# A change to a kernel

A Trainium2 kernel in raw Bass. Each change is traced through the code before it is run; then its result is given, and at the end why.

## The inputs

From the reference program:

~~~python
kernel_name = 'mk_flamingo_gated_d1_seqx_r2_4cf26c'
~~~

The reference program's inputs, by name, type and shape:

~~~text
x: float32 [8, 512, 512]
ctx_1024: float32 [8, 512, 512]
mask_BxS2_bf0: bool [8, 512]
g_xattn: float32 [1]
g_ffn: float32 [1]
L0_xattn_Wq: float32 [512, 512]
L0_xattn_bq: float32 [512]
L0_xattn_Wk: float32 [512, 512]
L0_xattn_bk: float32 [512]
L0_xattn_Wv: float32 [512, 512]
L0_xattn_bv: float32 [512]
L0_xattn_Wo: float32 [512, 512]
L0_xattn_bo: float32 [512]
L0_xattn_rel_bias: float32 [16, 127]
L0_ffn_w_ln1: float32 [512]
L0_ffn_Wq: float32 [512, 1024]
L0_ffn_Wkva: float32 [512, 96]
L0_ffn_Wkvb: float32 [64, 512]
L0_ffn_Wo: float32 [1024, 512]
L0_ffn_w_ln2: float32 [512]
L0_ffn_Wgate: float32 [512, 8]
L0_ffn_expert_bias: float32 [8]
L0_ffn_Wg: float32 [8, 512, 256]
L0_ffn_Wu: float32 [8, 512, 256]
L0_ffn_Wd: float32 [8, 256, 512]
L0_ffn_sWg: float32 [1, 512, 256]
L0_ffn_sWu: float32 [1, 512, 256]
L0_ffn_sWd: float32 [1, 256, 512]
~~~

## The kernel

This version passes the check below. Parts that the changes do not touch are left out, as marked.

~~~python
from contextlib import ExitStack
import numpy as np
import concourse.bass as bass
from concourse import mybir
F32 = mybir.dt.float32
F16 = mybir.dt.float16
U8 = mybir.dt.uint8
I32 = mybir.dt.int32
ALU = mybir.AluOpType
ACT = mybir.ActivationFunctionType
AX_X = mybir.AxisListType.X
P = 128
B = 8
S = 512
D = 512
NT = S // P
NK = D // P
H = 16
DH = 32
# ... lines 20 to 22 left out
R = 64
E = 8
I = 256
# ... lines 26 to 38 left out
def pass_a(nc, x, ctxt, maskb, g_gate, wq, bq, wk, bk, wv, bv, wo, bo, strips, ident, x1, mask_rows, qk_rows):
    with ExitStack() as ctx:
# ... lines 41 to 43 left out
        def sem(name):
            used.append(ctx.enter_context(nc.semaphore("a_" + name)))
            return used[-1]
# ... lines 47 to 137 left out
        def before(kind, b, count=lambda j: True):
# ... lines 139 to 152 left out
        def _(sp):
# ... lines 154 to 163 left out
            def stack(kind, b, of, g, part):
# ... lines 165 to 170 left out
                if part:
                    rows = mask_rows.rearrange("(b h) n -> b h n", h=H)
                    sp.dma_start(k_stack[3 * DH:3 * DH + 1, g * HG:(g + 1) * HG, :],
                                 rows[bass.ds(of * 1, 1), g * HG:(g + 1) * HG, :]).then_inc(stacked[g], 16)
# ... lines 175 to 546 left out
                                c = (g * HG + hh) * DH
                                last = mm(out_bank[hh * DH:(hh + 1) * DH, i * P:(i + 1) * P], v[:, j, c:c + DH],
                                          turned[:, quad % 2, hh, j, :], start=(j == 0), stop=(j == NT - 1),
                                          tile_position=(0, hh * DH))
                        last.then_inc(summed, 1)
            pe.wait_ge(idn_loaded, 16)
            pe.wait_ge(ones_set, 2)
            for job in rounds["first"]:
                if job[0] in (CT, XT):
                    transposes("first", 0, job)
                else:
                    if job == (Q, 0):
                        pe.wait_ge(b_split, 3)
                        pe.wait_ge(w_split, 4)
                        pe.wait_ge(left, 2 * NT)
                    product("first", 0, job)
            with pe.Fori(0, B - 1) as b:
                body("steady", b)
            body("last", B - 1)
    return used
def pass_b(nc, x1, w_norm, wq, wkva, wkvb, wo, cos_sin, swap, causal, ident, z1, x_sorted, qk_rows, used):
    with ExitStack() as ctx:
        def sb(name, shape, dt=F32):
            return ctx.enter_context(nc.sbuf_tensor("b_" + name, shape, dt))
        def sem(name):
            return ctx.enter_context(nc.semaphore("b_" + name))
        bank = [ctx.enter_context(nc.psum_tensor(f"b_bank{i}", [P, 512], F32)) for i in range(8)]
        score_bank, turn_bank, out_bank, job_bank = bank[0:2], bank[2:4], bank[4], bank[5:8]
        RING = len(job_bank)
        KR = slice(R, R + DH)
        wq_hi = sb("wq_hi", [P, NK, 2 * D], F16)
        wq_lo = sb("wq_lo", [P, NK, 2 * D], F16)
        wa_hi = sb("wa_hi", [P, NK, R + DH], F16)
        wa_lo = sb("wa_lo", [P, NK, R + DH], F16)
        wb_hi = sb("wb_hi", [P, D], F16)
        wb_lo = sb("wb_lo", [P, D], F16)
        wo_hi = sb("wo_hi", [P, NG, D], F16)
        wo_lo = sb("wo_lo", [P, NG, D], F16)
        wn = sb("wn", [P, NK])
        idn = sb("idn", [P, P])
        swp = sb("swp", [P, P], F16)
        rot = sb("rot", [P, 4, S])
        tri = sb("tri", [P, STRIP])
        q_stack = sb("q_stack", [P, H, S], F16)
        k_stack = sb("k_stack", [P, H, S], F16)
        k_stack2 = sb("k_stack2", [P, H, S], F16)
        zi = sb("zi", [P, NT, D])
        zn = sb("zn", [P, NT, D])
        zo = sb("zo", [P, NT, D])
        hn = sb("hn", [P, NT, D])
        ht_hi = sb("ht_hi", [P, NK, S], F16)
        ht_lo = sb("ht_lo", [P, NK, S], F16)
        o_hi = sb("o_hi", [P, NG, S], F16)
        o_lo = sb("o_lo", [P, NG, S], F16)
        lat_hi = sb("lat_hi", [P, S], F16)
        lat_lo = sb("lat_lo", [P, S], F16)
        kr_hi = sb("kr_hi", [R + DH, S], F16)
        kr_lo = sb("kr_lo", [R + DH, S], F16)
        kn_hi = sb("kn_hi", [P, S], F16)
        kn_lo = sb("kn_lo", [P, S], F16)
        qn_hi = sb("qn_hi", [P, S], F16)
        qn_lo = sb("qn_lo", [P, S], F16)
        qu_hi = sb("qu_hi", [P, S], F16)
        qu_lo = sb("qu_lo", [P, S], F16)
        qr_hi = sb("qr_hi", [P, S], F16)
        qr_lo = sb("qr_lo", [P, S], F16)
        rc = sb("rc", [P, S])
        rs = sb("rs", [P, S])
        v = sb("v", [P, NT, D])
        prob = sb("prob", [P, 4, S])
        turned = sb("turned", [P, 2, HG, NT, P])
        stage = turned[:].rearrange("p s h j q -> p s (h j q)")
        normal = sb("normal", [P, S])
        stats = sb("stats", [P, NT, 6])
        mv = sb("mv", [P, NT, 2])
        small = sb("small", [P, NT, 6])
        power = sb("power", [P, 1])
        low = sb("low", [P, 8])
        zero = sb("zero", [P, D])
        den = sb("den", [P, 2, NT * HG])
# ... lines 627 to 633 stand in the diff
        rot_cos, rot_sum, rot_hi, rot_lo = sem("rot_cos"), sem("rot_sum"), sem("rot_hi"), sem("rot_lo")
        k_stacked = [sem(f"k_stacked{g}") for g in range(NG)]
        qn_stacked = [sem(f"qn_stacked{g}") for g in range(NG)]
        qr_stacked = [sem(f"qr_stacked{g}") for g in range(NG)]
        z1_stored = [sem(f"z1_stored{i}") for i in range(NT)]
        kn_kept, qn_kept, qr_kept = sem("kn_kept"), sem("qn_kept"), sem("qr_kept")
        zero_set, zeroed = sem("zero_set"), sem("zeroed")
        scored, biased, exped, turned_done = sem("scored"), sem("biased"), sem("exped"), sem("turned_done")
        kept_act, kept_dve = sem("kept_act"), sem("kept_dve")
        summed, recip_done, normed = sem("summed"), sem("recip_done"), sem("normed")
        o_hi_done, o_lo_done = sem("o_hi_done"), sem("o_lo_done")
        QUADS = UNITS // HG
        GS = NT * HG
        LAG, TAIL = 3, 6
        NS = 6
        STK_K, STK_Q = 16 * 6, 16 * 2
        scale_nope = 1.0 / (WS * 8.0)
        DVE_KEEPS = [n for n in range(UNITS) if n % 2]
        def kept_upto(eng, b, low, high):
            for kept, mine in ((kept_act, [n for n in range(UNITS) if n not in DVE_KEEPS]), (kept_dve, DVE_KEEPS)):
                if any(low <= n <= high for n in mine):
                    eng.wait_ge(kept, b * len(mine) + sum(n <= high for n in mine))
        HT, LAT, KSW, K, V, QN, QR, QSW, SP, O = "ht", "lat", "kswap", "k", "v", "qn", "qr", "qswap", "spread", "o"
        G3 = NG - 1
        own = [((K, G3), 1), ((QN, G3), 5), ((QR, G3), 9), ((QSW, G3), 12)]
        ahead = [((HT, 0), 11), ((HT, 1), 12), ((HT, 2), 14), ((HT, 3), 15),
                 ((LAT, 0), GS + 5), ((KSW, 0), GS + 8), ((QN, 0), GS + 9), ((K, 0), GS + 10), ((QR, 0), GS + 14),
                 ((QSW, 0), 2 * GS + 1)]
        for g in range(1, NG - 1):
            at = GS * (g + 1)
            ahead += [((K, g), at + 4), ((QN, g), at + 8), ((QR, g), at + 12), ((QSW, g), at + 15)]
        own += [((SP, g), GS * (g + 1) + 3 - (g == G3)) for g in range(NG)]
        ahead += [((V, 0), UNITS), ((V, 1), UNITS + 3), ((V, 2), UNITS + 6), ((V, 3), UNITS + 7)]
        own += [((O, t), UNITS + 8 + t) for t in range(NT)]
        order = sorted(own + ahead, key=lambda j: j[1])
        rounds = {
            "first": [(HT, k) for k in range(NK)] + [(LAT, 0), (KSW, 0)]
                     + [(m, g) for g in range(NG - 1) for m in (K, QN, QR, QSW)] + [(V, t) for t in range(NT)],
            "steady": [j for j, _ in order],
            "last": [j for j, _ in sorted(own, key=lambda j: j[1])],
        }
        ends = {j: s for j, s in order}
        STEPS = max(ends.values()) + 1
        split_kinds = (HT, LAT, K, QN, QR)
        turns = {"first": ["k"] + list(range(NG - 1)), "steady": [G3, "k"] + list(range(NG - 1)), "last": [G3]}
        turn_step = {r: ends[(KSW, 0) if r == "k" else (QSW, r)] + 4 for r in turns["steady"]}
        def before(kind, b, count=lambda j: True):
            n = {k: sum(count(j) for j in r) for k, r in rounds.items()}
            return 0 if kind == "first" else n["first"] + n["steady"] * b
        def upto(kind, b, job):
            return before(kind, b) + rounds[kind].index(job) + 1
        def split_upto(kind, b, job):
            is_split = lambda j: j[0] in split_kinds
            r = rounds[kind]
            return before(kind, b, is_split) + sum(is_split(j) for j in r[:r.index(job) + 1])
        def turns_upto(kind, b, r):
            first = 0 if kind == "first" else len(turns["first"]) + len(turns["steady"]) * b
            return first + turns[kind].index(r) + 1
        def bank_of(kind, job):
            return job_bank[rounds[kind].index(job) % RING]
        def ended(kind, step):
            return [j for j in rounds[kind] if ends[j] == step]
        def batch_of(kind, b, g):
            return 0 if kind == "first" else b if g == G3 else b + 1
        def reuse(eng, kind, b, g, kept):
            if g > 0 or kind != "first":
                eng.wait_ge(kept, batch_of(kind, b, g) * (32 * NG) + 32 * g)
        loads = [(wa_hi[:], wa_lo[:], wkva.rearrange("(k p) n -> p k n", p=P), P, NK, R + DH),
                 (wb_hi[0:R, :], wb_lo[0:R, :], wkvb, R, 1, D),
                 (wq_hi[:, :, 0:D], wq_lo[:, :, 0:D], wq[:, 0:D].rearrange("(k p) n -> p k n", p=P), P, NK, D),
                 (wq_hi[:, :, D:2 * D], wq_lo[:, :, D:2 * D], wq[:, D:2 * D].rearrange("(k p) n -> p k n", p=P), P, NK, D),
                 (wo_hi[:], wo_lo[:], wo.rearrange("(g p) n -> p g n", p=P), P, NG, D)]
        def staged(n):
            _, _, src, rows, k, w = loads[n]
            a = stage[0:rows, n % 2, 0:k * w]
            return a.rearrange("p (k n) -> p k n", k=k) if len(src.shape) == 3 else a
        block = ctx.enter_context(nc.Block())
        @block.sync
        def _(sp):
            def keep(src, of, g, kind, kept):
                for low in range(2):
                    sp.dma_start(qk_rows[bass.ds(of * NG + g, 1), kind, low].rearrange("a p n -> p (a n)"), src[low][:]).then_inc(kept, 16)
            def rows(stack, row, of, g, kind, low, stacked):
                sp.dma_start(stack[row * DH:(row + 1) * DH, g * HG:(g + 1) * HG, :],
                             qk_rows[bass.ds(of * NG + g, 1), kind, low].rearrange("a (h p) n -> p (a h) n", p=DH)).then_inc(stacked[g], 16)
            def stack(kind, b, g):
                of = batch_of(kind, b, g)
                if g == 0:
                    sp.wait_ge(rot_lo, turns_upto(kind, b, "k"))
                    sp.nop(nofuse=True)
                sp.wait_ge(left, upto(kind, b, (K, g)))
                keep((kn_hi, kn_lo), of, g, 0, kn_kept)
                for to, row, src in ((k_stack, 1, kr_hi), (k_stack, 3, kr_hi), (k_stack2, 1, kr_lo)):
                    sp.dma_start(to[row * DH:(row + 1) * DH, g * HG:(g + 1) * HG, :],
                                 src[KR, :].unsqueeze(1).broadcast_to([DH, HG, S])).then_inc(k_stacked[g], 16)
                sp.wait_ge(left, upto(kind, b, (QN, g)))
                keep((qn_hi, qn_lo), of, g, 1, qn_kept)
                sp.wait_ge(kn_kept, of * (32 * NG) + 32 * (g + 1))
                for to, row, low in ((k_stack, 0, 0), (k_stack, 2, 0), (k_stack2, 0, 1)):
                    rows(to, row, of, g, 0, low, k_stacked)
                sp.wait_ge(rot_lo, turns_upto(kind, b, g))
                keep((qr_hi, qr_lo), of, g, 2, qr_kept)
                sp.wait_ge(qn_kept, of * (32 * NG) + 32 * (g + 1))
                for low in range(2):
                    rows(q_stack, 2 * low, of, g, 1, low, qn_stacked)
                sp.wait_ge(qr_kept, of * (32 * NG) + 32 * (g + 1))
                for low in range(2):
                    rows(q_stack, 2 * low + 1, of, g, 2, low, qr_stacked)
            def load(b):
                sp.dma_start(zi[:], x1[bass.ds(b * 1, 1), :, :].rearrange("a (t p) n -> p (a t) n", p=P)).then_inc(x_loaded, 16)
            def body(kind, b):
                if kind == "steady":
                    sp.wait_ge(z_ready, b * NT + NT)
                    load(b + 1)
                stack(kind, b, G3)
                for g in range(NG - 1 if kind == "steady" else 0):
                    stack(kind, b, g)
                for t in range(NT):
                    sp.wait_ge(left, upto(kind, b, (O, t)))
                    sp.dma_start(z1[bass.ds(b * 1, 1), t * P:(t + 1) * P, :].rearrange("a p n -> p (a n)"),
                                 zo[:, t, :]).then_inc(z1_stored[t], 16)
            load(0)
            def weights(n):
                src = loads[n][2]
                if n >= 2:
                    sp.wait_ge(w_split, n - 1)
                sp.dma_start(staged(n), src).then_inc(w_loaded[n % 2], 16)
                if n == 0:
                    for dst, src in ((idn[:], ident), (swp[:], swap), (rot[:], cos_sin), (tri[:], causal), (wn[:], w_norm)):
                        sp.dma_start(dst, src).then_inc(const_loaded, 16)
            for n in range(4):
                weights(n)
            for g in range(NG - 1):
                stack("first", 0, g)
                if g == 0:
                    weights(4)
            with sp.Fori(0, B - 1) as b:
                body("steady", b)
            body("last", B - 1)
            for i in range(NT):
                sp.wait_ge(z1_stored[i], 16 * (B + 1))
            sp.wait_ge(zeroed, 16 * (3 * B + 1))
        @block.gpsimd
# ... lines 777 to 785 stand in the diff
                    var, done = mv[:, t, 1:2], (b * NT + t) * NS
                    pool.wait_ge(mv_done, b * NT + t + 1)
                    pool.nop(nofuse=True)
                    nc.gpsimd.tensor_scalar(s[0], var, EPS, None, ALU.add).then_inc(small_done, 1)
                    pool.wait_ge(small_done, done + 1)
                    nc.gpsimd.tensor_tensor(s[1], s[0], power[:], ALU.pow).then_inc(small_done, 1)
                    pool.wait_ge(small_done, done + 2)
                    nc.gpsimd.tensor_tensor(s[2], s[1], s[1], ALU.mult).then_inc(small_done, 1)
                    pool.wait_ge(small_done, done + 3)
                    nc.gpsimd.tensor_tensor(s[3], s[2], var, ALU.mult).then_inc(small_done, 1)
                    pool.wait_ge(small_done, done + 4)
                    pool.nop(nofuse=True)
                    nc.gpsimd.tensor_scalar(s[4], s[3], EPS, None, ALU.add).then_inc(small_done, 1)
                    pool.wait_ge(small_done, done + 5)
                    nc.gpsimd.tensor_tensor(s[5], s[4], power[:], ALU.pow).then_inc(small_done, 1)
            def rotate(kind, b, r):
                part, job, hi, lo = (KR, (KSW, 0), kr_hi, kr_lo) if r == "k" else (slice(0, P), (QSW, r), qr_hi, qr_lo)
                if r == "k":
                    if kind == "first":
                        pool.wait_ge(small_done, NT * NS)
                    else:
                        pool.wait_ge(o_lo_done, b * NG + 1)
                pool.wait_ge(left, upto(kind, b, job))
                nc.gpsimd.tensor_tensor(rc[part, :], rc[part, :], rs[part, :], ALU.add).then_inc(rot_sum, 1)
                pool.wait_ge(rot_hi, turns_upto(kind, b, r))
                nc.gpsimd.tensor_tensor(lo[part, :], rc[part, :], hi[part, :], ALU.subtract).then_inc(rot_lo, 1)
                if r == "k":
                    pool.wait_ge(rot_lo, turns_upto(kind, b, r))
            def body(kind, b):
                more = kind == "steady"
                if more:
                    norms(b + 1)
                for step in range(STEPS + 6):
                    for r in turns[kind]:
                        if turn_step[r] == step:
                            rotate(kind, b, r)
                    g, off = divmod(step - GS, GS)
                    if 0 <= g < NG and off == 6:
                        pool.wait_ge(o_hi_done, b * NG + g + 1)
                        nc.gpsimd.tensor_tensor(o_lo[:, g, :], normal[:], o_hi[:, g, :], ALU.subtract).then_inc(o_lo_done, 1)
            norms(0)
            for r in turns["first"]:
                rotate("first", 0, r)
            with pool.Fori(0, B - 1) as b:
                body("steady", b)
            body("last", B - 1)
        @block.scalar
        def _(act):
            def high(kind, b, job):
                m, n = job
                if m not in split_kinds:
                    return
                act.wait_ge(job_done, upto(kind, b, job))
                src, scale = bank_of(kind, job)[:], 1.0 / WS
                if m == HT:
                    out, scale = ht_hi[:, n, :], wn[:, n:n + 1]
                elif m == LAT:
                    out, src = lat_hi[0:R + DH, :], src[0:R + DH]
                elif m == K:
                    reuse(act, kind, b, n, kn_kept)
                    out = kn_hi[:]
                elif m == QN:
                    reuse(act, kind, b, n, qn_kept)
                    out, scale = qn_hi[:], scale_nope
                else:
                    out = qu_hi[:]
                nc.scalar.activation(out, src, ACT.Copy, scale=scale).then_inc(hi_done, 1)
            def rotated(kind, b, r):
                if r == "k":
                    if kind != "first":
                        act.wait_ge(k_stacked[G3], b * STK_K + STK_K)
                    out, src = kr_hi[KR, :], rc[KR, :]
                else:
                    reuse(act, kind, b, r, qr_kept)
                    out, src = qr_hi[:], rc[:]
                act.wait_ge(rot_sum, turns_upto(kind, b, r))
                nc.scalar.activation(out, src, ACT.Copy).then_inc(rot_hi, 1)
            def scaled(b, t):
                act.wait_ge(small_done, (b * NT + t) * NS + NS)
                act.wait_ge(z_ready, b * NT + t + 1)
# ... lines 866 to 914 left out
            act.wait_ge(zero_set, 1)
# ... lines 916 to 931 left out
        def _(dve):
            def leave(kind, b, job):
                m, n = job
                src, scale, r = bank_of(kind, job)[:], 1.0 / WS, turns[kind]
                if m in split_kinds:
# ... lines 937 to 945 left out
                    elif m == LAT:
                        hi, lo, src = lat_hi[0:R + DH, :], lat_lo[0:R + DH, :], src[0:R + DH]
                    elif m == K:
                        hi, lo = kn_hi[:], kn_lo[:]
                    elif m == QN:
                        hi, lo, scale = qn_hi[:], qn_lo[:], scale_nope
                    else:
                        hi, lo = qu_hi[:], qu_lo[:]
                    nc.vector.scalar_tensor_tensor(out=lo, in0=src, scalar=scale, in1=hi, op0=ALU.mult,
                                                   op1=ALU.subtract).then_inc(left, 1)
                    return
                dve.wait_ge(job_done, upto(kind, b, job))
                if m == KSW or m == QSW:
                    part, table = (KR, 3) if m == KSW else (slice(0, P), 1)
                    dve.wait_ge(rot_cos, turns_upto(kind, b, "k" if m == KSW else n))
                    nc.vector.tensor_tensor(rs[part, :], src[part], rot[part, table, :], ALU.mult).then_inc(left, 1)
                elif m == V:
                    if kind != "first":
                        dve.wait_ge(summed, b * QUADS + QUADS)
                    nc.vector.tensor_scalar(v[:, n, :], src, 1.0 / WS, None, ALU.mult).then_inc(left, 1)
                elif m == SP:
                    if n:
                        dve.wait_ge(o_lo_done, b * NG + n)
                    nc.vector.tensor_copy(normal[:], src).then_inc(left, 1)
                else:
                    dve.wait_ge(moved, b * NT + n + 1)
                    nc.vector.scalar_tensor_tensor(out=zo[:, n, :], in0=src, scalar=1.0 / WS, in1=zo[:, n, :],
                                                   op0=ALU.mult, op1=ALU.add).then_inc(left, 1)
            def moments(b, t):
                dve.wait_ge(x_loaded, b * 16 + 16)
                nc.vector.bn_stats(stats[:, t, :], zi[:, t, :]).then_inc(stats_done, 1)
                dve.wait_ge(stats_done, b * NT + t + 1)
                dve.nop(nofuse=True)
                nc.vector.bn_aggr(mv[:, t, :], stats[:, t, :]).then_inc(mv_done, 1)
            def normalise(b, t, more=True):
                dve.wait_ge(mv_done, b * NT + t + 1)
                dve.wait_ge(small_done, (b * NT + t) * NS + 2)
                if more:
                    dve.wait_ge(moved, (b - 1) * NT + t + 1)
                    dve.wait_ge(h_ready, (b - 1) * NT + t + 1)
                nc.vector.tensor_scalar(zn[:, t, :], zi[:, t, :], mv[:, t, 0:1], small[:, t, 1:2], ALU.subtract,
                                        ALU.mult).then_inc(z_ready, 1)
            def body(kind, b):
                for step in range(STEPS + 2):
                    if step < UNITS:
                        g, i, hh = unit_of(step)
                        w = (i + 1) * P
                        dve.wait_ge(scored, b * UNITS + step + 1)
                        if step >= 4:
                            dve.wait_ge(turned_done, b * UNITS + step - 3)
                        at = (NT - 1 - i) * P
                        dve.nop(nofuse=True)
                        nc.vector.tensor_tensor_reduce(out=prob[:, step % 4, 0:w], in0=score_bank[step % 2][:, 0:w],
                                                       in1=tri[:, at:at + w], scale=-1.0, scalar=3e38,
                                                       op0=ALU.add, op1=ALU.min,
                                                       accum_out=low[:, step % 8:step % 8 + 1]).then_inc(biased, 1)
                    n = step - LAG
                    if n in DVE_KEEPS:
                        i = unit_of(n)[1]
                        if n >= 2 * HG:
                            dve.wait_ge(summed, b * QUADS + n // HG - 1)
                        dve.wait_ge(turned_done, b * UNITS + n + 1)
                        nc.vector.tensor_copy(turned[:, n // HG % 2, n % HG, 0:i + 1, :],
                                              turn_bank[n % 2][:, 0:(i + 1) * P].rearrange("p (j q) -> p j q", q=P)
                                              ).then_inc(kept_dve, 1)
                    g, off = divmod(step - GS, GS)
                    if 0 <= g < NG and off == 1:
                        dve.wait_ge(exped, b * UNITS + (g + 1) * GS)
                        nc.vector.reciprocal(rden[:, g % 2, :], den[:, g % 2, :]).then_inc(recip_done, 1)
                    if 0 <= g < NG and off == 6:
                        dve.wait_ge(summed, b * QUADS + (g + 1) * NT)
                        dve.wait_ge(left, upto(kind, b, (SP, g)))
                        nc.vector.tensor_tensor(normal[:], out_bank[:], normal[:], ALU.mult).then_inc(normed, 1)
                    if kind == "steady" and 4 <= step < 4 + NT:
                        moments(b + 1, step - 4)
                    if kind == "steady" and 6 <= step < 6 + NT:
                        normalise(b + 1, step - 6)
                    for job in ended(kind, step - 2):
                        leave(kind, b, job)
            def split(n):
# ... lines 1026 to 1032 stand in the diff
            for t in range(NT):
                normalise(0, t, more=False)
            split(0)
            split(1)
            dve.wait_ge(const_loaded, 80)
            for job in rounds["first"]:
                if job in ((QN, 0), (V, 0)):
                    for n in ((2, 3) if job == (QN, 0) else (4,)):
                        split(n)
                leave("first", 0, job)
            with dve.Fori(0, B - 1) as b:
                body("steady", b)
            body("last", B - 1)
        @block.tensor
        def _(pe):
            mm = nc.tensor.matmul
            def free(kind, b, job):
                n = rounds[kind].index(job)
                if kind != "first" or n >= RING:
                    pe.wait_ge(left, before(kind, b) + (n - RING + 1 if n >= RING else 0))
            def chain(o, pairs, begins, ends_it):
                for n, ((lh, ll), (rh, rl)) in enumerate(pairs):
                    mm(o, lh, rh, start=(begins and n == 0), stop=False)
                    mm(o, lh, rl, start=False, stop=False)
                    last = mm(o, ll, rh, start=False, stop=(ends_it and n == len(pairs) - 1))
                return last
            def run(kind, b, job, parts=range(NK)):
                m, n = job
                o = bank_of(kind, job)
                parts = list(parts)
                if parts[0] == 0:
                    free(kind, b, job)
                if m == HT:
                    of = 0 if kind == "first" else b + 1
                    pe.wait_ge(h_ready, of * NT + NT)
                    for t in range(NT):
                        last = nc.tensor.transpose(o[:, t * P:(t + 1) * P], hn[:, t, n * P:(n + 1) * P], idn[:])
                elif m in (LAT, QN, QR):
                    if m == LAT and parts[0] == 0:
                        pe.wait_ge(left, upto(kind, b, (HT, NK - 1)))
                    c = slice(0, R + DH) if m == LAT else slice((2 * n + (m == QR)) * P, (2 * n + (m == QR) + 1) * P)
                    wh, wl = (wa_hi, wa_lo) if m == LAT else (wq_hi, wq_lo)
                    o = o[0:R + DH] if m == LAT else o[:]
                    last = chain(o, [((wh[:, k, c], wl[:, k, c]), (ht_hi[:, k, :], ht_lo[:, k, :])) for k in parts],
                                 parts[0] == 0, parts[-1] == NK - 1)
                elif m == KSW:
                    pe.wait_ge(left, upto(kind, b, (LAT, 0)))
                    pe.nop(nofuse=True)
                    mm(o[:], swp[:], lat_hi[:], start=True, stop=False)
                    last = mm(o[:], swp[:], lat_lo[:], start=False, stop=True)
                elif m == QSW:
                    pe.wait_ge(left, upto(kind, b, (QR, n)))
                    mm(o[:], swp[:], qu_hi[:], start=True, stop=False)
                    last = mm(o[:], swp[:], qu_lo[:], start=False, stop=True)
                elif m == K:
                    c = slice(n * P, (n + 1) * P)
                    last = chain(o[:], [((wb_hi[:, c], wb_lo[:, c]), (lat_hi[:], lat_lo[:]))], True, True)
                elif m == V:
                    c = slice(n * P, (n + 1) * P)
                    last = chain(o[:], [((lat_hi[:, c], lat_lo[:, c]), (wb_hi[:], wb_lo[:]))], True, True)
                elif m == SP:
                    pe.wait_ge(recip_done, b * NG + n + 1)
                    for t in range(NT):
                        for hh in range(HG):
                            c = t * HG + hh
                            last = mm(o[hh * DH:(hh + 1) * DH, t * P:(t + 1) * P],
                                      rden[:, n % 2, c:c + 1].broadcast_to([P, DH]), idn[:], start=True, stop=True,
                                      tile_position=(0, hh * DH))
                else:
                    c = slice(n * P, (n + 1) * P)
                    last = chain(o[:], [((o_hi[:, k, c], o_lo[:, k, c]), (wo_hi[:, k, :], wo_lo[:, k, :])) for k in parts],
                                 parts[0] == 0, parts[-1] == NK - 1)
                if m not in (LAT, QN, QR, O) or parts[-1] == NK - 1:
                    last.then_inc(job_done, 1)
            def fill(kind, b, step):
                for job in rounds[kind]:
                    end = ends[job]
                    if job[0] in (LAT, QN, QR):
                        if end - NK < step <= end:
                            run(kind, b, job, [step - end + NK - 1])
                    elif step == end and job[0] == O:
                        if job[1] == 0:
                            pe.wait_ge(o_lo_done, b * NG + NG - 1)
                            for t in range(2):
                                run(kind, b, (O, t), range(NK - 1))
                            pe.wait_ge(o_lo_done, b * NG + NG)
                        run(kind, b, job, range(NK - 1 if job[1] < 2 else 0, NK))
                    elif step == end:
                        run(kind, b, job)
            def body(kind, b):
                for step in range(STEPS + 1):
                    if step < UNITS:
                        g, i, hh = unit_of(step)
                        if step % GS == 0:
                            pe.wait_ge(k_stacked[g], b * STK_K + STK_K)
                            pe.wait_ge(qn_stacked[g], b * STK_Q + STK_Q)
                            pe.wait_ge(qr_stacked[g], b * STK_Q + STK_Q)
                        if step >= 2:
                            pe.wait_ge(biased, b * UNITS + step - 1)
                        h, w, c = g * HG + hh, (i + 1) * P, slice(i * P, (i + 1) * P)
                        mm(score_bank[step % 2][:, 0:w], q_stack[:, h, c], k_stack[:, h, 0:w], start=True, stop=False)
                        mm(score_bank[step % 2][:, 0:w], q_stack[:, h, c], k_stack2[:, h, 0:w], start=False,
                           stop=True).then_inc(scored, 1)
                    fill(kind, b, step)
                    n = step - LAG
                    if 0 <= n < UNITS:
                        pe.wait_ge(exped, b * UNITS + n + 1)
                        if n >= 2:
                            kept_upto(pe, b, n - 2, n - 2)
                        for j in range(unit_of(n)[1] + 1):
                            last = nc.tensor.transpose(turn_bank[n % 2][:, j * P:(j + 1) * P],
                                                       prob[:, n % 4, j * P:(j + 1) * P], idn[:])
                        last.then_inc(turned_done, 1)
                    m = step - TAIL
                    if m >= 0 and m % HG == HG - 1 and m < UNITS:
                        quad = m // HG
                        g, i = divmod(quad, NT)
                        kept_upto(pe, b, quad * HG, quad * HG + HG - 1)
                        if quad == 0:
                            pe.wait_ge(left, before(kind, b))
                        if i == 0 and g > 0:
                            pe.wait_ge(normed, b * NG + g)
                        for j in range(i + 1):
                            for hh in range(HG):
                                c = (g * HG + hh) * DH
                                last = mm(out_bank[hh * DH:(hh + 1) * DH, i * P:(i + 1) * P], v[:, j, c:c + DH],
                                          turned[:, quad % 2, hh, j, :], start=(j == 0), stop=(j == i),
# ... lines 1160 to 1172 stand in the diff
class Count:
    def __init__(self, turn, c, size):
        self.turn, self.c, self.size = turn, c, size
        self.n = c if isinstance(turn, int) else turn * size + c
        self.slot = c % size
        self.use = c // size if isinstance(turn, int) else turn + c // size
    def back(self, steps):
        return Count(self.turn, self.c - steps, self.size)
    def within(self, low, high):
        return isinstance(self.turn, int) and low <= self.c <= high
def pass_c(nc, x1, z1, g_gate, w_norm, w_route, b_route, wg, wu, wd, swg, swu, swd, ident, earlier, starts, before_e,
           xn_rows, x_sorted, y_sorted, base_rows, out):
    with ExitStack() as ctx:
        def sb(name, shape, dt=F32):
            return ctx.enter_context(nc.sbuf_tensor("c_" + name, shape, dt))
        def sem(name):
            return ctx.enter_context(nc.semaphore("c_" + name))
        bank = [ctx.enter_context(nc.psum_tensor(f"c_bank{i}", [P, 512], F32)) for i in range(8)]
        turn_bank, up_bank, hid_bank, down_bank = bank[0:2], bank[2:4], bank[4:6], bank[6:8]
        X = E + 1
        gu_hi = sb("gu_hi", [P, X * NK, 2 * I], F16)
        gu_lo = sb("gu_lo", [P, X * NK, 2 * I], F16)
        d_hi = sb("d_hi", [P, X * NI, D], F16)
        d_lo = sb("d_lo", [P, X * NI, D], F16)
        r_hi = sb("r_hi", [P, NK, E], F16)
        r_lo = sb("r_lo", [P, NK, E], F16)
        stage = sb("stage", [P, 3, NK * I])
        r_stage = sb("r_stage", [P, NK, E])
        wn = sb("wn", [P, D])
        idn = sb("idn", [P, P])
        before_p = sb("before_p", [P, P], F16)
        ones = sb("ones", [P, P], F16)
        before_x = sb("before_x", [P, E, E])
        start_row = sb("start_row", [P, NB])
        br = sb("br", [P, E])
        gate = sb("gate", [P, 2])
        z = sb("z", [P, 2, NT, D])
        xn = sb("xn", [P, 2, NT, D])
        zf, xf = z[:].rearrange("p a t n -> p (a t) n"), xn[:].rearrange("p a t n -> p (a t) n")
        x_in, z_in, x1_in, y_out = zf[:, 0:4], zf[:, 4:8], xf[:, 0:4], xf[:, 4:8]
        y_first, y_second, sums = zf[:, 0:4], zf[:, 4:8], xf[:, 0:4]
        xt_hi = sb("xt_hi", [P, 2, NK, P], F16)
        xt_lo = sb("xt_lo", [P, 2, NK, P], F16)
        th = sb("th", [P, 2, I])
        hid = sb("hid", [P, 2, I])
        h_hi = sb("h_hi", [P, 2, NI, P], F16)
        h_lo = sb("h_lo", [P, 2, NI, P], F16)
        squares = hid_bank + up_bank
        small = sb("small", [P, 2, 3, NT])
        power = sb("power", [P, NT])
        logit = sb("logit", [P, NT, E])
        top = sb("top", [P, NT, E])
        two = sb("two", [P, NT, E])
        rest = sb("rest", [P, NT, E])
        sel = sb("sel", [P, NT, E])
        ex = sb("ex", [P, NT, E])
        tot = sb("tot", [P, 2, NT])
        share = sb("share", [P, TT, E])
        chosen = sb("chosen", [P, TT, E], F16)
        count = sb("count", [P, E])
        count_i = sb("count_i", [P, 2, E], I32)
        padded = sb("padded", [P, E])
        lesser = sb("lesser", [P, E, E])
        start = sb("start", [P, 2, E])
        row = sb("row", [P, TT, E])
        place = sb("place", [P, 4, TT])
        place_i = sb("place_i", [P, TT, 2], I32)
        hit = sb("hit", [P, TT, E])
        weight = sb("weight", [P, 2, TT])
        started = sb("started", [P, NB, E])
        block_x = sb("block_x", [P, NB])
        block_i = sb("block_i", [P, NB], I32)
        index = sb("index", [P, 4, 2], I32)
        w_loaded = [sem(f"w_loaded{i}") for i in range(3)]
        w_hi_done, w_split, r_loaded, r_split, const_loaded, const_set, gate_ready, two_set = (
            sem("w_hi_done"), sem("w_split"), sem("r_loaded"), sem("r_split"), sem("const_loaded"), sem("const_set"),
            sem("gate_ready"), sem("two_set"))
        z_loaded = [sem(f"z_loaded{i}") for i in range(2)]
        xn_stored = [sem(f"xn_stored{i}") for i in range(2)]
        summed_up, small_done, x_ready = sem("summed_up"), sem("small_done"), sem("x_ready")
# ... lines 1253 to 1275 left out
        def tile(rows, j):
            return rows[bass.ds(j * 1, 1), :, :].rearrange("a p n -> p (a n)")
# ... lines 1278 to 1385 left out
        def _(pool):
# ... lines 1387 to 1411 left out
            with pool.Fori(0, TT // 4) as i:
                for u in range(4):
# ... lines 1414 to 1419 left out
                    for c, rows in enumerate((y_first, y_second)):
                        pool.indirect_dma_start(rows[:, u], None, y_sorted, bass.IndirectOffsetOnAxis(index[:, u, c:c + 1], 0)
# ... lines 1422 to 1492 left out
        def _(dve):
# ... lines 1494 to 1590 left out
            rank(v.tensor_copy(padded[:], count_i[:, 1]))
            after()
            rank(v.tensor_tensor(lesser[:], before_x[:], padded[:].unsqueeze(1).broadcast_to([P, E, E]), ALU.mult))
# ... lines 1594 to 1596 left out
            rank(v.tensor_tensor(start[:, 1], start[:, 0], padded[:], ALU.add))
# ... lines 1598 to 1660 left out
            with dve.Fori(0, TT // 4) as i:
                for u in range(4):
                    dve.wait_ge(x1_loaded[u], i * 16 + (4 * TT + 16))
                    dve.wait_ge(gathered[u], i * 32 + 32)
                    for c, (rows, did) in enumerate(((y_first, first_added), (y_second, added))):
                        if c:
                            dve.wait_ge(first_added, i * 4 + (u + 1))
                        nc.vector.scalar_tensor_tensor(
                            out=sums[:, u], in0=rows[:, u],
# ... lines 1670 to 1672 left out
        def _(pe):
# ... lines 1674 to 1676 left out
            def turn(rows, j, u, base):
                pe.wait_ge(split_lo, j + (AHEAD + base - 1))
                for k in range(NK):
                    last = nc.tensor.transpose(turn_bank[u % 2][:, k * P:(k + 1) * P], rows[:, k * P:(k + 1) * P], idn[:])
# ... lines 1681 to 1773 left out
def kernel(**inputs):
# ... lines 1775 to 1816 left out
    mask_rows = nc.dram_tensor("mask_rows", (B * H, S), F16, kind="Internal").ap()
# ... lines 1818 to 1833 left out
~~~

## The check

Each version is built for the chip and then run in the instruction-level simulator with its race detector on. The run must end, and the outputs must be finite and agree with the reference within bounds. A version can fail by a data race, a semaphore race, a deadlock, NaN or inf, wrong values, a read of memory that it has not written, or a refusal by the build. The simulator fills memory that was never written with NaN and refuses most reads of bytes that still belong to an earlier tile.

## Change 1, to the kernel above

~~~diff
--- before.py
+++ after.py
@@ -627,7 +627,7 @@
         rden = sb("rden", [P, 2, NT * HG])
         w_loaded = [sem(f"w_loaded{i}") for i in range(2)]
         w_free, w_split, const_loaded, power_set = sem("w_free"), sem("w_split"), sem("const_loaded"), sem("power_set")
-        padded = sem("padded")
+        padded, k_padded = sem("padded"), sem("k_padded")
         x_loaded, stats_done, mv_done, small_done, z_ready, h_ready, moved = (
             sem("x_loaded"), sem("stats_done"), sem("mv_done"), sem("small_done"), sem("z_ready"), sem("h_ready"), sem("moved"))
         job_done, hi_done, left = sem("job_done"), sem("hi_done"), sem("left")
@@ -777,9 +777,12 @@
         def _(pool):
             nc.gpsimd.memset(power[:], -0.5).then_inc(power_set, 1)
             nc.gpsimd.memset(zero[:], 0.0).then_inc(zero_set, 1)
+            pool.wait_ge(zero_set, 1)
+            nc.gpsimd.memset(k_stack2[2 * DH:P, :, :], 0.0).then_inc(k_padded, 1)
             for s in used:
                 pool.sem_clear(s)
             pool.wait_ge(power_set, 1)
+            pool.wait_ge(k_padded, 1)
             def norms(b):
                 for t in range(NT):
                     s = [small[:, t, i:i + 1] for i in range(NS)]
@@ -1026,7 +1029,7 @@
                 dve.wait_ge(w_free, n + 1)
                 nc.vector.scalar_tensor_tensor(out=loads[n][1], in0=staged(n), scalar=WS, in1=loads[n][0], op0=ALU.mult,
                                                op1=ALU.subtract).then_inc(w_split, 1)
-            for rows in (k_stack2[2 * DH:P, :, :], wb_hi[R:P, :], wb_lo[R:P, :], lat_hi[R + DH:P, :], lat_lo[R + DH:P, :]):
+            for rows in (wb_hi[R:P, :], wb_lo[R:P, :], lat_hi[R + DH:P, :], lat_lo[R + DH:P, :]):
                 nc.vector.memset(rows, 0.0).then_inc(padded, 1)
             for t in range(NT):
                 moments(0, t)
@@ -1160,13 +1163,14 @@
                                           tile_position=(0, hh * DH))
                         last.then_inc(summed, 1)
             pe.wait_ge(const_loaded, 80)
-            pe.wait_ge(padded, 5)
+            pe.wait_ge(padded, 4)
             for job in rounds["first"]:
                 needed = {(LAT, 0): 1, (K, 0): 2, (QN, 0): 4}
                 if job in needed:
                     pe.wait_ge(w_split, needed[job])
                 run("first", 0, job)
             pe.wait_ge(w_split, len(loads))
+            pe.wait_ge(k_padded, 1)
             with pe.Fori(0, B - 1) as b:
                 body("steady", b)
             body("last", B - 1)
~~~

### Trace

1. The hunks in order.
   - Semaphores: `k_padded` is added beside `padded`.
   - Pool head: a wait on `zero_set`, a memset of `k_stack2[2 * DH:P, :, :]` with `then_inc(k_padded, 1)`, and, after the clears, a wait on `k_padded`.
   - Vector: the `k_stack2` rows leave the tuple of memsets, so five become four.
   - Tensor: `padded` is awaited at 4 instead of 5, and `k_padded` at 1 is awaited before the loop.

2. Count of `padded`. The tuple now holds `wb_hi[R:P]`, `wb_lo[R:P]`, `lat_hi[R + DH:P]` and `lat_lo[R + DH:P]`: four increments. `pe.wait_ge(padded, 4)` is met only when all four have completed. Could 4 be reached with one still missing? No other printed line increments `padded`, so no. Any wait on it in the omitted scalar lines cannot be seen.

3. Count of `k_padded`. One memset, outside any loop, gives the value 1. Pool and PE both wait for at least 1, and nothing decrements it. The clears run over `used`, which is pass_a's returned list; `k_padded` is created by pass_b's `sem`, which does not append there.

4. Legality and extent of the new operand. `2 * DH` is 64, so the memset covers partitions 64 to 127 of an SBUF F16 tensor, 16 x 512 = 8192 elements or 16384 bytes per partition. It touches no PSUM, and the Trainium skill lists memset among GpSimd's operations. The access is contiguous inside its own tensor. No buffer is added, so SBUF space is unchanged.

5. Who else writes these bytes? In `stack`, writes into `k_stack2` use rows 1 (`kr_lo`) and 0 (`rows(to, row, ...)` with low 1). Row 0 is partitions 0–31, row 1 is 32–63. No DMA touches 64–127, on the first, a middle or the last batch, so the zeros persist across all eight batches and a single memset suffices.

6. Who reads them, and when first? The second score matmul uses `k_stack2[:, h, 0:w]` over all 128 partitions, in `body`. The first reader is therefore steady step 0 with b = 0, after `pe.wait_ge(k_padded, 1)`. That increment is attached to the memset itself, so it marks completion. In later trips and `body("last", B - 1)` the wait stands earlier on the same queue.

7. Could Pool block itself? `zero` is memset with `zero_set` +1, then Pool waits for 1; the producer is ahead on the same queue and depends on nothing. Next comes the memset, then the clears, `power_set` and `k_padded`, each with its producer already issued. Scalar's `zero_set` wait at 1 is also still satisfied, because waiting consumes nothing. No cycle arises: the norms begin later, but their inputs `mv_done` come from Vector, which waits on nothing from `k_padded`.

8. Do the clears now race with something? They still follow issue of the Pool memsets, and the semaphores involved, `power_set`, `zero_set` and `k_padded`, are pass_b's. If hardware numbers were shared between the passes, the existing names would be exposed likewise; how the builder hands out numbers is not printed. One more semaphore is small, though the total cannot be formed.

9. Neighbours in memory. Does `k_stack2` overlie a pass_a buffer still in use? The removed Vector memset was the first printed work in its position, with no printed wait before it, whereas the new one waits only for `zero_set`. Both stand at the start of pass_b's block, so the move opens no earlier window that the printed lines show. The ordering at the pass boundary lies in omitted or builder code.

10. Vector and Pool share an SBUF port. The Trainium skill says that contention there is an exclusive lock that delays, so it affects time only. The skill's warning that Pool cores do not synchronise between instructions matters only for cross-core reads: the memset reads nothing, and its PE reader waits on the semaphore.

11. Does removing the Vector memset drop an order that others used? DMAs into partitions 0–63 are disjoint. They also follow `rot_lo`, which Pool increments in `rotate` after its `k_padded` wait, so the memset precedes them anyway.

12. Weighing: the riskiest new access is PE's read of `k_stack2` rows 64–127 against the Pool memset, and `pe.wait_ge(k_padded, 1)` before the loop closes it. Counts match, and values are the same zeros. What remains open is unseen lines and semaphore numbering. The forecast is a pass.

Verdict before the run: it passes the check (chance of passing: 86 in 100).

### Result

The version passed the check. It also gave the right result on a Trainium2 chip.

## Why change 1 passed

A near version failed with a data race:

~~~text
RaceCondition: Serialization hazard (Pool instruction with Q7 core 4 writing SBUF partitions 64-79 then Pool instruction with Q7 core 0 writing SBUF partitions 64-79): the earlier instruction is Pool instruction #105 and engine Pool is only synchronized with Pool instructions through #103 when the current instruction issues; two Q7 cores both reading, or both writing, the same 16 SBUF partitions at the same time can corrupt data and hang the Pool engine (seen on trn2 hardware). Make the Pool engine wait for the earlier instruction's completion before it issues the current one.
Earlier instruction:
[cut]
~~~

From that version to this one:

~~~diff
--- before.py
+++ after.py
@@ -778,8 +778,10 @@
             nc.gpsimd.memset(power[:], -0.5).then_inc(power_set, 1)
             nc.gpsimd.memset(zero[:], 0.0).then_inc(zero_set, 1)
+            pool.wait_ge(zero_set, 1)
             nc.gpsimd.memset(k_stack2[2 * DH:P, :, :], 0.0).then_inc(k_padded, 1)
             for s in used:
                 pool.sem_clear(s)
             pool.wait_ge(power_set, 1)
+            pool.wait_ge(k_padded, 1)
             def norms(b):
                 for t in range(NT):
~~~

The easiest place to break is on the Pool queue itself. `zero` starts at partition 0, so core 4 writes partitions 64–79; `k_stack2[2 * DH:P, :, :]` starts at partition 64, so core 0 writes them. The rule comes from the message: two cores writing the same 16 partitions must be separated by a completion wait or an explicit drain, because program order does not separate them.

`pool.wait_ge(zero_set, 1)` supplies that wait. The near version lacks it, and its message gives exactly this order, core 4 first and then core 0. Instruction #105 is likely the `zero` memset; the text that would name the pair is cut. `power` came earlier with the same start, so each core finished it before its share of `zero`.

`pool.wait_ge(k_padded, 1)` guards the other side. The later norms work on all partitions through `small[:, t, ...]`, putting core 4 on 64–79 after core 0; `mv_done` orders Vector's work, not the memset. Either wait alone is not run.

Before the change the two leading memsets both started at 0. The code treats `KR`, which starts at 64, likewise: waits on `small_done`, `o_lo_done` and `rot_lo` surround it.

The PE read is separately ordered by its own `k_padded` wait.

The trace in hindsight. The forecast was right. It was reached without the main hazard: steps 2 to 6 close the counts, the zeroed rows and PE's read, but no step closes the Pool-to-Pool writes.

Step 10 is false: "matters only for cross-core reads: the memset reads nothing". Two cores writing the same 16 partitions also conflict, here core 4 under `zero` and core 0 under the new memset, both on 64–79.

Step 12 is false in "the riskiest new access is PE's read": the near version's run failed on the Pool write pair.

Step 7 quotes the `zero_set` wait but tests it only for deadlock. Steps 8 and 9 left semaphore numbering and the pass boundary to unseen lines; this version's simulator pass and right chip result showed no failure there.

To carry over. When a GpSimd instruction with a different start partition is inserted, recount which core touches which 16 partitions for it and for its Pool neighbours on both sides, and look for a completion wait between each pair that overlaps on different cores, writes included.
